# A change to a kernel

A Trainium2 kernel in raw Bass. Each change is traced through the code before it is run; then its result is given, and at the end why.

## The inputs

The reference program's inputs, by name, type and shape:

~~~text
L0_attn_x: float32 [8, 512, 256]
L0_attn_qkv_w: float32 [768, 256]
L0_attn_qkv_b: float32 [768]
L0_attn_w1w: float32 [64, 256]
L0_attn_w2w: float32 [64, 256]
L0_attn_r1w: float32 [64, 256]
L0_attn_r2w: float32 [64, 256]
L0_attn_memv_w: float32 [256, 256]
L0_attn_memv_b: float32 [256]
L0_attn_memg_w: float32 [16, 256]
L0_attn_memg_b: float32 [16]
L0_attn_mem_scale: float32 [16]
L0_attn_iter_mix: float32 []
L0_attn_out_w: float32 [256, 256]
L0_attn_out_b: float32 [256]
L0_attn_decay_logits: float32 [16]
L0_ffn_w1: float32 [4, 256, 1024]
L0_ffn_b1: float32 [4, 1024]
L0_ffn_w2: float32 [4, 1024, 256]
L0_ffn_b2: float32 [4, 256]
L0_ffn_wr: float32 [256, 4]
L0_ffn_br: float32 [4]
~~~

## The kernel

This version passes the check below. Parts that the changes do not touch are left out, as marked.

~~~python
from contextlib import ExitStack
import numpy as np
import concourse.bass as bass
from concourse import mybir
F32, F16, BF16, I32 = mybir.dt.float32, mybir.dt.float16, mybir.dt.bfloat16, mybir.dt.int32
ACT = mybir.ActivationFunctionType
ALU = mybir.AluOpType
AX = mybir.AxisListType
P = 128
B, T, D, H = 8, 512, 256, 16
DH = D // H
KC = D // P
C = T // P
NP2 = H // 2
NL = 6
W_SCALE = 64.0
M_SCALE = 2048.0
# ... lines 18 to 21 left out
COL_END = 1296
LN_EPS = 1e-5
RSQRT_SEED = float(0x5F3759DF)
E, F = 4, 1024
N = B * T
HC = F // P
ROWS = 256
TILES = 2 * N // ROWS + E - 1
TABLE = TILES + 2
EARLY = (2 * (N - T) - E * (ROWS - 1) + ROWS - 1) // ROWS
LATE = TABLE - EARLY
UNROLLED = EARLY - 2
SURE = 2 * (N - 2 * T) // E // ROWS
# ... lines 35 to 41 stand in the diff
    return [
        ("late_maxima", 0), ("scores", 0), ("late_maxima", 1), ("o_tokens", 0), ("scores", 1), ("scores", 2), ("o_tokens", 1),
# ... lines 44 to 104 left out
    def __init__(self, eng, apart=False):
        self.eng, self.apart, self.k, self.product, self.sums, self.turn = eng, apart, None, {}, [], 0
# ... lines 107 to 109 left out
        eng = self.eng
# ... lines 111 to 130 left out
def attention_and_ffn(nc, x_tok, x_tr, w_proj, qk_bias, v_bias, mem_bias, gate_bias, mem_scale, iter_mix, decay_logits, w_out,
                      out_bias, w_route, b_route, w_1, b_1, w_2, b_2, out):
    ctx = ExitStack()
    with ctx:
        sb = lambda name, shape, dt: ctx.enter_context(nc.sbuf_tensor(name, shape, dt))
        ps = lambda name: ctx.enter_context(nc.psum_tensor(name, [P, 512], F32))
        sem = lambda name: ctx.enter_context(nc.semaphore(name))
        dram = lambda name, shape, dt: nc.dram_tensor(name, shape, dt, kind="Internal").ap()
# ... lines 139 to 142 left out
        sums = dram("sums", (N + ROWS, D), F32)
        c_rows = dram("c_rows", (E, D), F32)
        def carve(arena, at, shape, dt):
            size = 4 if dt in (F32, I32) else 2
            n = int(np.prod(shape))
            flat = arena[:, at // 4:at // 4 + n * size // 4]
            flat = flat if dt == F32 else flat.bitcast(dt)
            if len(shape) > 1:
                axes = " ".join(f"a{m}" for m in range(len(shape)))
                flat = flat.rearrange(f"p ({axes}) -> p {axes}", **{f"a{m}": shape[m] for m in range(len(shape))})
            return flat, at + n * size
        arena_a = sb("arena_a", [P, 73728 // 4], F32)
        arena_b = sb("arena_b", [P, 59552 // 4], F32)
# ... lines 156 to 160 left out
        decay_t, at = carve(arena_a, at, (H, 2 * P), F32)
        mv_even, at = carve(arena_a, at, (C, D), F32)
        probs, after_probs = carve(arena_b, 0, (10, T), F32)
        w_stage, _ = carve(arena_b, 0, (KC, COL_END), F32)
        w_hi, at = carve(arena_b, after_probs, (KC, COL_END), F16)
        w_lo, at = carve(arena_b, at, (KC, COL_END), F16)
        x_f, at = carve(arena_b, at, (KC, T), F32)
# ... lines 168 to 171 left out
        qk_parts, at = carve(arena_b, at, (4, 2, T), F16)
        before_v_aug = at
        v_aug, at = carve(arena_b, at, (C, H, 32), F32)
        w_ffn, _ = carve(arena_a, 0, (E * CHUNKS * 2 * CHUNK,), F16)
        w_by_expert = w_ffn.rearrange("p (e w) -> p e w", e=E)
        w_raw, _ = carve(arena_a, 2 * 4 * CHUNK, (E * CHUNKS, CHUNK), F32)
        raw_chunks = lambda n, m=1: w_raw[:, n:n + m, :]
        g_hi, g_lo, xt_hi, xt_lo, rows_x, y_out = ([None, None] for _ in range(6))
        at = 0
# ... lines 181 to 183 left out
        g_32, at = carve(arena_b, at, (4, ROWS), F32)
        assert at <= after_probs
        at = after_probs
# ... lines 187 to 191 left out
        base, at = carve(arena_b, at, (E, D), F32)
        b2_all, at = carve(arena_b, at, (E, D), F32)
        c_sum, at = carve(arena_b, at, (D,), F32)
        tau, at = carve(arena_b, at, (TABLE,), F32)
        over, at = carve(arena_b, at, (TABLE,), F32)
        in_expert, at = carve(arena_b, at, (TABLE,), F32)
        tokens_of, at = carve(arena_b, at, (TABLE,), F32)
        rows_to, at = carve(arena_b, at, (TABLE,), F32)
        wrapped, at = carve(arena_b, at, (TABLE,), F32)
        past, at = carve(arena_b, at, (E - 1, TABLE,), F32)
        b1_now, at = carve(arena_b, at, (2, HC,), F32)
# ... lines 203 to 219 stand in the diff
        mask_ts = sb("mask_ts", [P, T], F32)
        before = sb("before", [P, P], BF16)
# ... lines 222 to 233 left out
        gb = sb("gb", [P, E * HC], F32)
# ... lines 235 to 241 left out
        gelu_warm = sb("gelu_warm", [P, 1], F32)
# ... lines 243 to 246 left out
        lane = sb("lane", [P, C], F32)
        mv_of = [mv_even, sb("mv_odd", [P, C, D], F32)]
        res_of = [sb(f"res{n}", [P, C, ROW], F32) for n in range(2)]
        o_t = sb("o_t", [P, 4, T], F32)
# ... lines 251 to 258 left out
        zs = sb("zs", [P, C, D], F32)
        z_t = sb("z_t", [P, C, KC, P], F32)
        fillers = outer[:, :, :, :].rearrange("p h c e -> p (h c e)")[:, 0:2 * ROW].rearrange("p (m d) -> p m d", m=2)
        decay_back = []
        for home in (zs[:, :, :].rearrange("p c d -> p (c d)"), z_t[:, :, :, :].rearrange("p c k t -> p (c k t)"),
                     mv_of[1][:, :, :].rearrange("p c d -> p (c d)"),
                     outer[:, :, :, :].rearrange("p h c e -> p (h c e)")[:, 2 * ROW:2 * ROW + 8 * P]):
            decay_back.append(home.rearrange("p (h t) -> p h t", h=4))
# ... lines 267 to 272 stand in the diff
            w2_raw.append(in_two(res_of[n][:, :, :].rearrange("p c d -> p (c d)")[:, 0:CHUNK]))
        c_by_quarter = o_t[:, 1, 0:D]
# ... lines 275 to 288 left out
        mean_var = sb("mean_var", [P, C, 2], F32)
        rs = sb("rs", [P, 4, C], F32)
# ... lines 291 to 312 left out
        st_ps = [ps(f"st{n}") for n in range(2)]
# ... lines 314 to 316 left out
        ms_ps = [ps(f"ms{n}") for n in range(2)]
# ... lines 318 to 327 left out
        st_ready, exp_done, pv_done, o_evac = map(sem, ("st_ready", "exp_done", "pv_done", "o_evac"))
        vm_ready, v_done, mv_done, ln_ready, ln_done = map(sem, (
            "vm_ready", "v_done", "mv_done", "ln_ready", "ln_done"))
        pool_chain, dve_chain_n, dve_chain_m, dve_chain_t, dve_chain_o, dve_chain_g, dve_chain_s = map(sem, (
            "pool_chain", "dve_chain_n", "dve_chain_m", "dve_chain_t", "dve_chain_o", "dve_chain_g", "dve_chain_s"))
        sq_done, ninv_done, outer_done, cs_ready, cs_read, memarg_done, memexp_done = map(sem, (
            "sq_done", "ninv_done", "outer_done", "cs_ready", "cs_read", "memarg_done", "memexp_done"))
        ot_ready, ot_read, z_done, zt_ready, zt_done, op_ready, y_done = map(sem, (
            "ot_ready", "ot_read", "z_done", "zt_ready", "zt_done", "op_ready", "y_done"))
        res_in = [sem(f"res_in{n}") for n in range(2)]
        bias_ready, bias_done, mvb_done, norm_ready = map(sem, ("bias_ready", "bias_done", "mvb_done", "norm_ready"))
        var_done, seed_log, seed_done = map(sem, ("var_done", "seed_log", "seed_done"))
        res_done, x1_done, x1_out_s, x1t_ready, x1t_done, lg_ready, lg_done = map(sem, (
            "res_done", "x1_done", "x1_out_s", "x1t_ready", "x1t_done", "lg_ready", "lg_done"))
        rank_in, rank_ready, rank_read, gate_arg, gate_exp, routed, scattered, lg_chain = map(sem, (
            "rank_in", "rank_ready", "rank_read", "gate_arg", "gate_exp", "routed", "scattered", "lg_chain"))
        slot_done, key_const = map(sem, ("slot_done", "key_const"))
        raw_in = [sem(f"raw_in{m}") for m in range(2 * E)]
        whi_done, wlo_done, table_done, table_chain, order_done = map(sem, ("whi_done", "wlo_done", "table_done", "table_chain", "order_done"))
        w2_in = sem("w2_in")
        gb_done, c_ready, c_read, c_out, base_in, base_chain, base_done = map(sem, (
            "gb_done", "c_ready", "c_read", "c_out", "base_in", "base_chain", "base_done"))
        rows_x_in = [sem(f"rows_x_in{n}") for n in range(2)]
# ... lines 351 to 358 stand in the diff
        N_TABLES = (2 * P - 1).bit_length() + (T - 1).bit_length()
# ... lines 360 to 362 left out
        def run(mine, i, ab, c, t):
            at = i if isinstance(i, int) else None
            parts = {"late_maxima": c, "late_maxima_rows": c, "maxima": ab, "maxima_rows": ab, "queries": ab and at != B - 1, "split": ab and at not in (0, B - 1), "tables": at == 0, "turn": at == 1, "first_weights": at == B, "first_expert": at == B - 1,
                     "first_rows": at == B, "load_w2": at == 0, "nothing": at == 1}
            for stage in ("o_tokens", "memory_gates", "z", "z_rows", "projection", "layernorm", "seed", "normalise", "x1_rows", "logits", "gates", "rank"):
# ... lines 368 to 381 left out
        def tail(mine, t, point):
            for stage, n in tail_stages.get((t, point), ()) if isinstance(t, int) else ():
                if stage in mine:
                    mine[stage](n)
        def ffn_schedule(eng, tile, before_late):
# ... lines 387 to 405 stand in the diff
            return (st_ps[0], st_ps[1], sm_ps[0], sm_ps[1])[hc % 4]
# ... lines 407 to 412 stand in the diff
        def _(sp):
            n_of = Counter(sp, apart=True)
            bc = lambda a, n: bass.AP(tensor=a.tensor, offset=0, ap=[[0, P], [1, n]])
            sp.dma_start(h_tmp[:, 0:1], decay_logits).then_inc(small_in, 16)
            sp.dma_start(alpha[:, 0:1], bc(iter_mix, 1)).then_inc(small_in, 16)
            def load_x(b):
                sp.dma_start(x_f[:, :, :], x_tr[:, bass.ds(value(b), 1), :, :].rearrange("p o k t -> p (o k) t")).then_inc(x_in, 16)
# ... lines 420 to 486 left out
            def load_rows(t, par):
                first = sp.value_load(tab_i[0:1, 1, bass.ds(value(t), 1)], min_val=0, max_val=E * REGION - ROWS)
                sp.dma_start(rows_x[par], slots[bass.ds(first, ROWS), :].rearrange("(r p) d -> p r d", p=P)).then_inc(rows_x_in[par], 16)
# ... lines 490 to 554 left out
            def tile(t, par, up, down):
                if up:
                    sp.wait_ge(xt_ready, n_of(t + 1))
                    sp.wait_ge(row_info, n_of(t + 1))
# ... lines 559 to 565 stand in the diff
                sp.wait_ge(table_done, 9)
            sp.wait_ge(st_ready, 40 * B)
            load_weights(2)
# ... lines 569 to 585 stand in the diff
            pool.memset(ident[:, :], 0.0).then_inc(pool_chain, 1)
            pool.memset(mask_st[:, :], 0.0).then_inc(pool_chain, 1)
            pool.memset(mask_ts[:, :], 0.0).then_inc(pool_chain, 1)
            pool.wait_ge(pool_chain, 3)
            pool.affine_select(out=ident[:, :], in_=ident[:, :], compare_op=ALU.not_equal, fill=1.0, base=0,
                               pattern=[[-1, P]], channel_multiplier=1).then_inc(ident_set, 1)
            def split_x(b, par):
                pool.wait_ge(xhi_done, n_of(b + 1))
                pool.tensor_tensor(x_lo[par][:, :, 2:], x_f[:, :, :], x_hi[par][:, :, 2:], ALU.subtract).then_inc(xlo_done, 1)
# ... lines 595 to 658 left out
            def step(i, par, ab, c, t):
                if c:
# ... lines 661 to 714 left out
                    pool.tensor_tensor(mv[:, :, :], mv[:, :, :], mem_b[:, :].unsqueeze(1).broadcast_to([P, C, D]), ALU.add).then_inc(mvb_done, 1)
                if c:
# ... lines 717 to 720 left out
                    pool.tensor_tensor(res[:, :, 0:D], res[:, :, 0:D], out_b[:, :].unsqueeze(1).broadcast_to([P, C, D]), ALU.add).then_inc(res_done, 1)
# ... lines 722 to 732 left out
            pool.wait_ge(c_read, 1)
            for n in range(2):
# ... lines 735 to 741 stand in the diff
                            pool.wait_ge(added, n_of(32 * (t - 1)))
                        n_of.stand(t)
                        pool.indirect_dma_start(sums, bass.IndirectOffsetOnAxis(ap=token_now[:, 1 - par, m:m + 1], axis=0),
                                                y_out[1 - par][:, m, :], None, compute_op=ALU.add).then_inc(added, 16)
                tail(mine, t, 1)
            def before_late():
                pool.wait_ge(x1_out_s, 16 * B)
            base_of_experts()
# ... lines 750 to 759 stand in the diff
            act.preload_act_table_set("natural_log_exp_and_others")
            act.wait_ge(small_in, 32)
            act.activation(h_tmp[:, 1:2], h_tmp[:, 0:1], ACT.Exp, scale=-1.0).then_inc(act_const, 1)
            act.activation(alpha[:, 1:2], alpha[:, 0:1], ACT.Exp, scale=-1.0).then_inc(act_const, 1)
# ... lines 764 to 768 left out
            act.activation(w_hi[:, :, 0:COL_VM], w_stage[:, :, 0:COL_VM], ACT.Copy, scale=W_SCALE).then_inc(w_hi_done, 1)
            def weights(n):
# ... lines 771 to 774 left out
                act.activation(w_ffn[:, 2 * CHUNK * n:2 * CHUNK * n + CHUNK], raw_chunks(n)[:, 0, :], ACT.Copy, scale=W_SCALE).then_inc(whi_done, 1)
            def queries(a, m):
# ... lines 777 to 779 left out
                act.activation(qk_parts[:, m, 0, :], ms_ps[m % 2][:, :], ACT.Identity, bias=qk_b[:, m:m + 1]).then_inc(qk_hi, 1)
# ... lines 781 to 785 left out
            def step(i, par, ab, c, t):
# ... lines 787 to 790 left out
                def values_in(n):
# ... lines 792 to 797 left out
                    act.activation(v_aug[:, n, :, 0:DH], ms_ps[0][:, 0:D].rearrange("p (h d) -> p h d", d=DH), ACT.Copy,
                                   scale=1.0 / W_SCALE).then_inc(v_done, 1)
# ... lines 800 to 805 left out
                def seed(_):
                    act.wait_ge(var_done, n_of(i - 1))
                    act.activation(rs[:, 2, :], rs[:, 0, :], ACT.Ln).then_inc(seed_log, 1)
                    act.wait_ge(seed_log, n_of(i - 1))
                    act.activation(rs[:, 1, :], rs[:, 2, :], ACT.Exp, scale=-0.5).then_inc(seed_done, 1)
# ... lines 811 to 860 left out
                def maxima_rows(b, half_no):
# ... lines 862 to 864 left out
                    act.activation(max_row[:, half_no, :, :], sm_ps[2][0:16, 0:2 * P].rearrange("r (p t) -> r p t", p=2), ACT.Copy,
                                   scale=-1.0 / M_SCALE).then_inc(mrow_done, 1)
# ... lines 867 to 885 left out
            act.activation(w_hi[:, :, COL_VM:], w_stage[:, :, COL_VM:], ACT.Copy, scale=W_SCALE).then_inc(w_hi_done, 1)
# ... lines 887 to 891 left out
            act.activation(gb[:, :], b1_all[:, :, :].rearrange("p e c -> p (e c)"), ACT.Gelu).then_inc(gb_done, 1)
# ... lines 893 to 895 left out
            act.activation(gelu_warm[:, :], gb[:, 0:1], ACT.Gelu)
            def tile(t, par, up, down):
                if up:
                    act.wait_ge(b1_set, n_of(t + 1))
                    for hc in range(HC):
                        act.wait_ge(u_ready, n_of(HC * t + hc + 1))
                        if hc >= 4 or later(t, 1):
# ... lines 903 to 917 stand in the diff
            pe.wait_ge(w_hi_done, 1)
            pe.wait_ge(dve_const, 1)
            def queries_and_keys(a, par, m, out):
                for kc in range(KC):
                    for n, (xs, ws) in enumerate(((x_hi, w_hi), (x_hi, w_lo), (x_lo, w_hi))):
                        last = pe.matmul(out[:, :], ws[:, kc, COL_QK + m * P:COL_QK + (m + 1) * P], xs[par][:, kc, 2:],
                                         start=kc == 0 and n == 0, stop=kc == KC - 1 and n == 2)
                last.then_inc(qk_ready, 1)
            def rows_of(t, par):
                if not later(t, 1):
                    pe.wait_ge(cs_read, 6 * B - 1)
                pe.wait_ge(rows_x_in[par], n_of(16 * half(t) + 16))
                if later(t, 1):
                    pe.wait_ge(xt_lo_s, n_of(t))
                for kc in range(KC):
                    for m in range(2):
                        last = pe.transpose(ms_ps[0][:, kc * ROWS + m * P:kc * ROWS + (m + 1) * P], rows_x[par][:, m, kc * P:(kc + 1) * P], ident[:, :])
                last.then_inc(xt_ready, 1)
            def step(i, par, ab, c, t):
# ... lines 937 to 946 left out
                def project(out, b_par, cols, n_cols, shift, start):
                    for kc in range(KC):
                        for n, (xs, ws) in enumerate(((x_hi, w_hi), (x_hi, w_lo), (x_lo, w_hi))):
                            last = pe.matmul(out, xs[b_par][:, kc, shift:shift + P], ws[:, kc, cols:cols + n_cols],
# ... lines 951 to 1079 left out
                def route(_):
# ... lines 1081 to 1083 left out
                    for n in range(C):
                        for kc in range(KC):
                            last = pe.matmul(out[:, E * n:E * n + E], x1_t[:, n, kc, :], w_r[:, kc, :],
                                             start=n == 0 and kc == 0, stop=kc == KC - 1, skip_group_check=True)
                    last.then_inc(lg_ready, 1)
                def rank(_):
# ... lines 1090 to 1093 left out
                    for n in range(C):
                        last = pe.matmul(out[:, E * (n + 1):E * (C + 1)], ones_b[:, :], taken[:, n:n + 1, :].broadcast_to([P, C - n, E]),
                                         start=False, stop=True, skip_group_check=True)
                    last.then_inc(rank_ready, 1)
                def expert_of_nothing(_):
# ... lines 1099 to 1101 left out
                    for hc in range(HC):
                        for e in range(E):
                            rows = w2_raw[2 * e + hc // 4][:, hc % 4 // 2, D * (hc % 2):D * (hc % 2) + D]
                            last = pe.matmul(pv_ps[32 * e:32 * e + 32, 0:D], gb[:, HC * e + hc:HC * e + hc + 1].broadcast_to([P, 32]), rows,
                                             start=hc == 0, stop=hc == HC - 1, skip_group_check=True)
                    last.then_inc(c_ready, 1)
# ... lines 1108 to 1116 left out
            for m in range(4):
                if m >= 2:
                    pe.wait_ge(qk_lo, m - 1)
                queries_and_keys(0, 0, m, ms_ps[m % 2])
            pe.wait_ge(const_in, 16 * N_CONST_IN)
            for kc in range(KC):
                last = pe.matmul(pv_ps[:, 0:D], v_b[:, kc:kc + 1].broadcast_to([P, P]), w_o[:, kc, :], start=kc == 0, stop=kc == KC - 1)
            last.then_inc(bias_ready, 1)
# ... lines 1125 to 1130 stand in the diff
                        pe.wait_ge(gelu_done, n_of(HC * t + hc - 3))
                    for kc in range(KC):
                        for n, (lo, xs) in enumerate(((0, xt_hi), (0, xt_lo), (1, xt_hi))):
                            at = CHUNK * (2 * kc + lo) + hc * P
                            last = pe.matmul(u_bank(hc)[:, 0:ROWS], w_by_expert[:, up_expert, at:at + P], xs[par][:, kc, :],
                                             start=kc == 0 and n == 0, stop=kc == KC - 1 and n == 2)
                    last.then_inc(u_ready, 1)
                def second_layer(hc):
# ... lines 1139 to 1144 left out
                    for m in range(2):
                        for n, (gs, lo) in enumerate(((g_hi, 0), (g_hi, 1), (g_lo, 0))):
                            last = pe.matmul(y_ps[1 - par][:, m * D:(m + 1) * D], gs[1 - par][:, hc, m * P:(m + 1) * P],
                                             w_by_expert[:, down_expert, at + lo * CHUNK:at + lo * CHUNK + D],
                                             start=hc == 0 and m == 0 and n == 0, stop=hc == HC - 1 and n == 2, skip_group_check=True)
                    if hc == HC - 1:
                        last.then_inc(y_ready, 1)
# ... lines 1152 to 1154 left out
                if up:
                    pe.wait_ge(xt_lo_s, n_of(t + 1))
                    if not later(t, 1):
                        pe.wait_ge(wlo_done, CHUNKS)
                    elif not later(t, SURE + 1) and later(t, SURE):
                        pe.wait_ge(wlo_done, CHUNKS * E)
# ... lines 1161 to 1163 left out
                    up_expert = bass.ds(pe.snap(expert_regs[1], min_val=0, max_val=E - 1), 1)
                for hc in range(HC):
                    if up and hc == 4:
                        pe.reg_load(expert_regs[2], tab_i[0:1, 0, bass.ds(value(t + 1), 1)])
                    if up:
# ... lines 1169 to 1175 stand in the diff
            mine = step(B + 1, 1, False, False, True)
            pe.wait_ge(table_done, 3)
            pe.wait_ge(exp_done, 40 * B)
            pe.wait_ge(mrow_done, 2 * B)
# ... lines 1180 to 1185 stand in the diff
            dve.wait_ge(act_const, 2)
            cnt = [0]
# ... lines 1188 to 1205 left out
            dve.scalar_tensor_tensor(w_lo[:, :, 0:COL_VM], w_stage[:, :, 0:COL_VM], W_SCALE, w_hi[:, :, 0:COL_VM], ALU.mult, ALU.subtract).then_inc(dve_const, 1)
            dve.wait_ge(ident_set, 1)
            dve.tensor_copy(ident_b[:, :], ident[:, :]).then_inc(dve_const, 1)
# ... lines 1209 to 1212 left out
            def deviation(mean_var, rs, k):
                var, y, h, u = (rs[:, n, :] for n in range(4))
                if k == 0:
                    return dve.tensor_scalar(var, mean_var[:, :, 1], LN_EPS, None, ALU.add)
                if k == 1:
                    return dve.tensor_scalar(h.bitcast(I32), var.bitcast(I32), 1, None, ALU.arith_shift_right)
                if k == 2:
                    return dve.tensor_scalar(y.bitcast(I32), h.bitcast(I32), -1.0, RSQRT_SEED, ALU.mult, ALU.add)
                if k == 3:
                    return dve.tensor_scalar(var, var, -0.5, None, ALU.mult)
                if k % 3 == 1:
                    return dve.tensor_tensor(u, y, y, ALU.mult)
                if k % 3 == 2:
                    return dve.tensor_tensor(h, u, var, ALU.mult)
                return dve.scalar_tensor_tensor(y, h, 1.5, y, ALU.add, ALU.mult)
# ... lines 1228 to 1379 left out
            def rows_low(t, par):
                dve.wait_ge(xt_hi_s, n_of(t + 1))
                dve.tensor_tensor(xt_lo[par], ms_ps[0][:, :].rearrange("p (k t) -> p k t", k=KC), xt_hi[par], ALU.subtract).then_inc(xt_lo_s, 1)
            def step(i, par, ab, c, t):
# ... lines 1384 to 1580 left out
                run({"first_weights": weights, "first_expert": first_expert,
# ... lines 1582 to 1584 left out
                     "memory_scores": lambda _: memory_scores(i - 2), "memory_gates": lambda _: gates(i - 2),
                     "first_rows": lambda _: rows_low(0, 0), "o_tokens": o_out, "z": z}, i, ab, c, t)
            for m in range(4):
                queries(0, m)
            dve.wait_ge(bias_ready, 1)
            dve.tensor_tensor(out_b[:, :], out_b[:, :], pv_ps[:, 0:D], ALU.add).then_inc(bias_done, 1)
# ... lines 1591 to 1596 stand in the diff
                if later(t, 2):
                    dve.wait_ge(gelu_done, n_of(HC * (t - 1)))
                dve.tensor_copy(b1_now[:, par, :].unsqueeze(1), b1_all[:, expert_of(t), :]).then_inc(b1_set, 1)
            def tile(t, par, up, down):
# ... lines 1601 to 1617 stand in the diff
                            dve.wait_ge(y_ready, n_of(t - 1))
                        dve.wait_ge(gelu_done, n_of(HC * t + hc + 1))
# ... lines 1620 to 1635 stand in the diff
                        dve.wait_ge(base_done, 1)
                    if later(t, 3):
                        dve.wait_ge(added, n_of(32 * (t - 2)))
                    expert, y = expert_of(t - 1), y_out[1 - par]
# ... lines 1640 to 1642 left out
                    for m in range(2):
                        dve.wait_ge(y_read, n_of(2 * (t - 1) + m + 1))
# ... lines 1645 to 1685 stand in the diff
    import numpy as np
# ... lines 1687 to 1690 left out
    w = np.concatenate([qkv_w[order], qkv_w[2 * D:], i["L0_attn_memv_w"], i["L0_attn_w1w"], i["L0_attn_r1w"], i["L0_attn_w2w"],
                        i["L0_attn_r2w"], i["L0_attn_memg_w"]], axis=0)
    by_part = lambda a: np.ascontiguousarray(np.asarray(a).reshape(KC, P, -1).transpose(1, 0, 2))
# ... lines 1694 to 1705 left out
def kernel(**inputs):
# ... lines 1707 to 1710 left out
    nc = bacc.Bacc("TRN2", target_bir_lowering=False, num_devices=1)
    arrays, args = {}, []
# ... lines 1713 to 1719 stand in the diff
~~~

## The check

Each version is built for the chip and then run in the instruction-level simulator with its race detector on. The run must end, and the outputs must be finite and agree with the reference within bounds. A version can fail by a data race, a semaphore race, a deadlock, NaN or inf, wrong values, a read of memory that it has not written, or a refusal by the build. The simulator fills memory that was never written with NaN and refuses most reads of bytes that still belong to an earlier tile.

## Change 1, to the kernel above

~~~diff
--- before.py
+++ after.py
@@ -35,7 +35,10 @@
 REGION = ROWS + N
 ROW = D + 4
 BLOCKS = N // P
-GROUPS = [(0, 8), (8, 16), (16, 24), (24, 28), (28, BLOCKS)]
+KEPT = 2
+FIRST_KEPT = TILES - KEPT
+KEPT_BLOCKS = KEPT * ROWS // P
+GROUPS = [(0, 8), (8, 20), (20, BLOCKS), (BLOCKS, BLOCKS + KEPT_BLOCKS)]
 CHUNK = 1024
 CHUNKS = 4
 def stages_of_a_step():
@@ -203,17 +206,23 @@
         gate_now, at = carve(arena_b, at, (2, 2,), F32)
         gate_part, at = carve(arena_b, at, (3, 2,), F32)
         token_now, at = carve(arena_b, at, (2, 2,), I32)
-        bst_f, at = carve(arena_b, at, (BLOCKS, 6), F32)
-        mean_var_f, at = carve(arena_b, at, (BLOCKS, 2), F32)
-        rs_f, at = carve(arena_b, at, (4, BLOCKS), F32)
-        shift_f, at = carve(arena_b, at, (BLOCKS,), F32)
+        ALL_BLOCKS = BLOCKS + KEPT_BLOCKS
+        bst_f, at = carve(arena_b, at, (ALL_BLOCKS, 6), F32)
+        mean_var_f, at = carve(arena_b, at, (ALL_BLOCKS, 2), F32)
+        rs_f, at = carve(arena_b, at, (4, ALL_BLOCKS), F32)
+        shift_f, at = carve(arena_b, at, (ALL_BLOCKS,), F32)
+        token_kept, at = carve(arena_b, at, (KEPT, ROWS // P), I32)
+        aside, at = carve(arena_b, at, (KEPT, ROWS // P), F32)
+        place_kept, at = carve(arena_b, at, (KEPT, ROWS // P), F32)
+        token_out, at = carve(arena_b, at, (KEPT, ROWS // P), I32)
         n_tok, at = carve(arena_b, at, (E,), I32)
         n_int, at = carve(arena_b, at, (E,), I32)
         starts, at = carve(arena_b, at, (E + 1,), F32)
         full, at = carve(arena_b, at, (E,), F32)
         early, at = carve(arena_b, at, (E,), F32)
         assert at <= before_v_aug
-        fin, at = carve(arena_a, 0, (BLOCKS, D), F32)
+        same, at = carve(arena_a, 4 * E * CHUNKS * CHUNK, (KEPT_BLOCKS, KEPT * ROWS), F32)
+        assert at <= 73728
         ident = sb("ident", [P, P], F32)
         ident_b = sb("ident_b", [P, P], BF16)
         mask_st = sb("mask_st", [P, P], BF16)
@@ -267,6 +276,18 @@
         flat_outer = outer[:, :, :, :].rearrange("p h c e -> p (h c e)")
         flat_probs, _ = carve(arena_b, 0, (10 * T,), F32)
         in_two = lambda home: home.rearrange("p (a t) -> p a t", a=2)
+        blocks_of = lambda home, n: home.rearrange("p (n d) -> p n d", d=D)[:, 0:n, :]
+        homes = [(0, blocks_of(o_t[:, :, :].rearrange("p a t -> p (a t)"), 8)), (8, blocks_of(flat_outer[:, 0:12 * D], 12)), (20, zs[:, :, :]),
+                 (24, blocks_of(z_t[:, :, :, :].rearrange("p c k t -> p (c k t)"), 4)), (28, mv_of[1][:, :, :])]
+        rows_kept = res_of[0]
+        def fin(n):
+            if n >= BLOCKS:
+                return rows_kept[:, n - BLOCKS, 0:D]
+            first, home = [h for h in homes if h[0] <= n][-1]
+            return home[:, n - first, :]
+        def home_of(n):
+            return len(homes) if n >= BLOCKS else len([h for h in homes if h[0] <= n]) - 1
+        GROUPS_IN_ORDER = [0, 1, 2, 3]
         w2_raw = [in_two(flat_outer[:, 2 * ROW + CHUNK:2 * ROW + 2 * CHUNK]), in_two(pts[:, :, :, :, :].rearrange("p a h c d -> p (a h c d)")),
                   in_two(flat_probs[:, 6 * T:8 * T]), in_two(flat_probs[:, 8 * T:10 * T]), in_two(mv_even.rearrange("p c d -> p (c d)")), o_t[:, 1::2, :]]
         for n in range(2):
@@ -351,8 +372,12 @@
         xt_ready, xt_hi_s, xt_lo_s, row_info, u_ready, gelu_done, ghi_done, hid_done = map(sem, (
             "xt_ready", "xt_hi_s", "xt_lo_s", "row_info", "u_ready", "gelu_done", "ghi_done", "hid_done"))
         y_ready, y_read, yg_done, added, b1_set, f_chain = map(sem, ("y_ready", "y_read", "yg_done", "added", "b1_set", "f_chain"))
-        fin_in = [sem(f"fin_in{n}") for n in range(len(GROUPS))]
-        fin_stats, fin_chain, fin_done, fin_done_pool, out_s = map(sem, ("fin_stats", "fin_chain", "fin_done", "fin_done_pool", "out_s"))
+        fin_in = [sem(f"fin_in{n}") for n in range(len(homes))]
+        fin_done = [sem(f"fin_done{n}") for n in range(len(homes) + 1)]
+        fin_stats, fin_chain, fin_var, fin_seed, fin_ready, out_s = map(sem, (
+            "fin_stats", "fin_chain", "fin_var", "fin_seed", "fin_ready", "out_s"))
+        kept_chain, kept_set, kept_rows_ready, same_done, kept_moved, kept_y_ready, kept_sum = map(sem, (
+            "kept_chain", "kept_set", "kept_rows_ready", "same_done", "kept_moved", "kept_y_ready", "kept_sum"))
         N_CONST_IN = 10
         N_ROWS_IN = 10
         JH = NP2 // 2
@@ -387,19 +412,25 @@
             for t in range(UNROLLED):
                 tile(t, t % 2, True, t > 0)
             before_late()
-            with eng.Fori(0, (TILES - UNROLLED) // 2) as k:
+            with eng.Fori(0, (FIRST_KEPT - UNROLLED) // 2) as k:
                 tile(Count(k, 2, UNROLLED), UNROLLED % 2, True, True)
                 tile(Count(k, 2, UNROLLED + 1), 1 - UNROLLED % 2, True, True)
+            for t in range(FIRST_KEPT, TILES):
+                tile(t, t % 2, True, True)
             tile(TILES, TILES % 2, False, True)
         def place_of(n):
             return (n + C - 1) % C
-        def of_pool(blocks):
-            return [n for n in blocks if n % 4 == 3]
-        def of_act(blocks):
-            return [n for n in blocks if n % 4 != 3]
+        def engine_of(n):
+            if n >= BLOCKS:
+                return "act" if n % 2 else "dve"
+            if n >= 20:
+                return ("act", "pool", "act", "dve")[n % 4]
+            return "pool" if n % 4 == 3 else "act"
+        def blocks_for(engine, g):
+            return [n for n in range(*GROUPS[g]) if engine_of(n) == engine]
         def half(t):
             return t // 2 if isinstance(t, int) else Count(t.k, t.a // 2, t.b // 2)
-        assert UNROLLED % 2 and not (TILES - UNROLLED) % 2
+        assert UNROLLED % 2 and not (FIRST_KEPT - UNROLLED) % 2 and KEPT == 2
         def ms_bank(i, n):
             return ms_ps[1 if isinstance(i, int) and i == B + 1 else n % 2]
         def u_bank(hc):
@@ -407,6 +438,8 @@
         maxima_blocks = (((0, 3, 0),), ((1, 3, 0),), ((0, 2, 0), (0, 0, 3 * P)), ((1, 2, 0), (1, 0, 3 * P)), ((0, 1, 0), (1, 1, 2 * P)))
         def later(i, n):
             return (i if isinstance(i, int) else i.b) >= n
+        def kept(t):
+            return isinstance(t, int) and t >= FIRST_KEPT
         def before_end(i, n):
             return not isinstance(i, int) or i + n < B
         @block.sync
@@ -559,7 +592,8 @@
                     if not later(t, SURE - 1) and later(t, SURE - 2):
                         sp.wait_ge(scattered, 128 * (B - 1))
                         sp.wait_ge(table_done, 6)
-                    load_rows(t + 2, par)
+                    if not kept(t):
+                        load_rows(t + 2, par)
                     tail(mine, t, 0)
             def before_late():
                 sp.wait_ge(scattered, 128 * B)
@@ -569,17 +603,17 @@
             mine = {"load_weights": load_weights, "store": lambda _: store(B - 1, 1)}
             ffn_schedule(sp, tile, before_late)
             for n in range(2):
-                sp.wait_ge(rows_x_in[n], 16 * ((TILES + 3 - n) // 2))
+                sp.wait_ge(rows_x_in[n], 16 * ((TILES + 1 - n) // 2))
             sums_by_block = sums[0:N, :].rearrange("(c p) d -> p c d", p=P)
-            out_by_block = out.rearrange("(c p) d -> p c d", p=P)
-            sp.wait_ge(added, 32 * TILES)
-            for g, (first, end) in enumerate(GROUPS):
-                sp.dma_start(fin[:, first:end, :], sums_by_block[:, first:end, :]).then_inc(fin_in[g], 16)
-            for first, end in GROUPS:
-                sp.wait_ge(fin_done, len(of_act(range(end))))
-                sp.wait_ge(fin_done_pool, len(of_pool(range(end))))
-                sp.dma_start(out_by_block[:, first:end, :], fin[:, first:end, :]).then_inc(out_s, 16)
-            sp.wait_ge(out_s, 16 * len(GROUPS))
+            out_by_block = out[0:N, :].rearrange("(c p) d -> p c d", p=P)
+            sp.wait_ge(added, 32 * FIRST_KEPT)
+            for n, (first, home) in enumerate(homes):
+                sp.dma_start(home, sums_by_block[:, first:first + home.shape[1], :]).then_inc(fin_in[n], 16)
+            for n in range(len(homes)):
+                first, home = homes[n]
+                sp.wait_ge(fin_done[n], home.shape[1])
+                sp.dma_start(out_by_block[:, first:first + home.shape[1], :], home).then_inc(out_s, 16)
+            sp.wait_ge(out_s, 16 * len(homes))
         @block.gpsimd
         def _(pool):
             n_of = Counter(pool)
@@ -735,7 +769,7 @@
                 load_residual(n, n)
             schedule(pool, step)
             def tile(t, par, up, down):
-                if down:
+                if down and not kept(t - 1):
                     for m in range(2):
                         pool.wait_ge(yg_done, n_of(2 * (t - 1) + m + 1))
                         if m == 0 and later(t, 2):
@@ -750,10 +784,41 @@
             pool.wait_ge(x1_out_s, 16 * (B - 1))
             mine = {"scatter": lambda _: scatter(B + 1, 1)}
             ffn_schedule(pool, tile, before_late)
-            for g, (first, end) in enumerate(GROUPS):
-                pool.wait_ge(fin_chain, 14 * (g + 1))
-                for n in of_pool(range(first, end)):
-                    pool.tensor_scalar(fin[:, n, :], fin[:, n, :], rs_f[:, 1, n:n + 1], shift_f[:, n:n + 1], ALU.mult, ALU.add).then_inc(fin_done_pool, 1)
+            def places_of_kept_rows():
+                pool.wait_ge(same_done, KEPT_BLOCKS + 1)
+                for k in range(KEPT):
+                    x = rows_x[(FIRST_KEPT + k) % 2]
+                    beyond = (aside, place_kept)[k][:, 0, :]
+                    pool.tensor_scalar(beyond, x[:, :, D], float(N), None, ALU.is_ge).then_inc(kept_chain, 1)
+                pool.wait_ge(kept_chain, 2)
+                pool.tensor_tensor(aside[:, 1, :], aside[:, 1, :], place_kept[:, 0, :], ALU.max).then_inc(kept_chain, 1)
+                pool.wait_ge(kept_chain, 3)
+                for k in range(KEPT):
+                    x = rows_x[(FIRST_KEPT + k) % 2]
+                    pool.tensor_scalar(place_kept[:, k, :], lane[:, 2 * k:2 * k + 2], float(N), None, ALU.add).then_inc(kept_chain, 1)
+                    pool.wait_ge(kept_chain, 4 + 4 * k)
+                    pool.tensor_tensor(place_kept[:, k, :], place_kept[:, k, :], x[:, :, D], ALU.subtract).then_inc(kept_chain, 1)
+                    pool.wait_ge(kept_chain, 5 + 4 * k)
+                    pool.tensor_tensor(place_kept[:, k, :], place_kept[:, k, :], aside[:, k, :], ALU.mult).then_inc(kept_chain, 1)
+                    pool.wait_ge(kept_chain, 6 + 4 * k)
+                    pool.tensor_tensor(place_kept[:, k, :], place_kept[:, k, :], x[:, :, D], ALU.add).then_inc(kept_chain, 1)
+                pool.wait_ge(kept_chain, 3 + 4 * KEPT)
+                pool.tensor_copy(token_out[:, :, :], place_kept[:, :, :]).then_inc(kept_chain, 1)
+            pool.wait_ge(kept_set, KEPT)
+            pool.wait_ge(added, 32 * FIRST_KEPT)
+            for n in range(KEPT_BLOCKS):
+                pool.indirect_dma_start(rows_kept[:, n, 0:D], None, sums, bass.IndirectOffsetOnAxis(ap=token_kept[:, n // 2, n % 2:n % 2 + 1], axis=0)).then_inc(kept_moved, 16)
+            places_of_kept_rows()
+            for g in GROUPS_IN_ORDER:
+                for n in blocks_for("pool", g):
+                    pool.wait_ge(fin_ready, GROUPS_IN_ORDER.index(g) + 1)
+                    pool.tensor_scalar(fin(n), fin(n), rs_f[:, 1, n:n + 1], shift_f[:, n:n + 1], ALU.mult, ALU.add).then_inc(fin_done[home_of(n)], 1)
+            pool.wait_ge(kept_chain, 4 + 4 * KEPT)
+            pool.wait_ge(fin_done[len(homes)], KEPT_BLOCKS)
+            pool.wait_ge(out_s, 16 * len(homes))
+            for n in range(KEPT_BLOCKS):
+                pool.indirect_dma_start(out, bass.IndirectOffsetOnAxis(ap=token_out[:, n // 2, n % 2:n % 2 + 1], axis=0), rows_kept[:, n, 0:D], None).then_inc(kept_moved, 16)
+            pool.wait_ge(kept_moved, 32 * KEPT_BLOCKS)
         @block.scalar
         def _(act):
             n_of = Counter(act)
@@ -903,15 +968,26 @@
                             act.wait_ge(hid_done, n_of(HC * t + hc - 3))
                         act.activation(g_32[:, hc % 4, :], u_bank(hc)[:, 0:ROWS], ACT.Gelu, bias=b1_now[:, par, hc:hc + 1],
                                        scale=1.0 / W_SCALE).then_inc(gelu_done, 1)
-                        if hc == 4:
+                        if hc == 4 and t != TILES - 1:
                             rows_high(t + 1, 1 - par)
                         if hc in (3, 7):
                             tail(mine, t, hc // 4)
             ffn_schedule(act, tile, lambda: None)
-            for g, (first, end) in enumerate(GROUPS):
-                act.wait_ge(fin_chain, 14 * (g + 1))
-                for n in of_act(range(first, end)):
-                    act.activation(fin[:, n, :], fin[:, n, :], ACT.Identity, bias=shift_f[:, n:n + 1], scale=rs_f[:, 1, n:n + 1]).then_inc(fin_done, 1)
+            def seed(g):
+                first, end = GROUPS[g]
+                at = GROUPS_IN_ORDER.index(g) + 1
+                act.wait_ge(fin_var, at)
+                act.activation(rs_f[:, 2, first:end], rs_f[:, 0, first:end], ACT.Ln).then_inc(fin_seed, 1)
+                act.wait_ge(fin_seed, 2 * at - 1)
+                act.activation(rs_f[:, 1, first:end], rs_f[:, 2, first:end], ACT.Exp, scale=-0.5).then_inc(fin_seed, 1)
+            def scaled(g):
+                for n in blocks_for("act", g):
+                    act.wait_ge(fin_ready, GROUPS_IN_ORDER.index(g) + 1)
+                    act.activation(fin(n), fin(n), ACT.Identity, bias=shift_f[:, n:n + 1], scale=rs_f[:, 1, n:n + 1]).then_inc(fin_done[home_of(n)], 1)
+            act.activation(gelu_warm[:, :], gb[:, 0:1], ACT.Exp)
+            for g in GROUPS_IN_ORDER:
+                seed(g)
+                scaled(g)
         @block.tensor
         def _(pe):
             n_of = Counter(pe)
@@ -1125,6 +1201,21 @@
             pe.wait_ge(w_hi_done, 2)
             pe.wait_ge(dve_const, 4)
             schedule(pe, step)
+            def kept_tokens_to_rows():
+                for n in range(KEPT_BLOCKS):
+                    token_col = rows_x[(FIRST_KEPT + n // 2) % 2][:, n % 2, D:D + 1]
+                    last = pe.matmul(ms_ps[1][:, n * P:(n + 1) * P], token_col.broadcast_to([P, P]), ident[:, :], start=n == 0, stop=n == KEPT_BLOCKS - 1,
+                                     skip_group_check=True)
+                last.then_inc(kept_rows_ready, 1)
+            def kept_sums():
+                pe.wait_ge(same_done, KEPT_BLOCKS)
+                for k in range(KEPT):
+                    pe.wait_ge(yg_done, 2 * (FIRST_KEPT + k + 1))
+                    for n in range(2):
+                        for to in range(KEPT_BLOCKS):
+                            last = pe.matmul(st_ps[to // 2][:, to % 2 * D:(to % 2 + 1) * D], same[:, 2 * k + n, to * P:(to + 1) * P], y_out[(FIRST_KEPT + k) % 2][:, n, :],
+                                             start=k == 0 and n == 0 and to % 2 == 0, stop=k == KEPT - 1 and n == 1, skip_group_check=True)
+                last.then_inc(kept_y_ready, 1)
             def tile(t, par, up, down):
                 def first_layer(hc):
                     if hc >= 4 or later(t, 1):
@@ -1169,7 +1260,9 @@
                         first_layer(hc)
                     if down:
                         second_layer(hc)
-                    if up and hc == 3:
+                    if up and hc == 3 and t == TILES - 1:
+                        kept_tokens_to_rows()
+                    elif up and hc == 3:
                         rows_of(t + 1, 1 - par)
                     if up and hc in (1, 5):
                         tail(mine, t, hc // 4)
@@ -1180,6 +1273,7 @@
             expert_regs = [pe.alloc_register(f"expert_{n}") for n in ("before", "now", "next")]
             pe.reg_load(expert_regs[2], tab_i[0:1, 0, 0:1])
             ffn_schedule(pe, tile, lambda: pe.wait_ge(table_done, 9))
+            kept_sums()
         @block.vector
         def _(dve):
             n_of = Counter(dve)
@@ -1591,6 +1685,8 @@
             schedule(dve, step)
             mine = step(B + 1, 1, False, False, True)
             NF = 5
+            def links_of(t):
+                return NF * t - (t - FIRST_KEPT + 1) if kept(t) else NF * t
             def expert_of(t):
                 return bass.ds(dve.value_load(tab_i[0:1, 2, bass.ds(value(t), 1)], min_val=0, max_val=E - 1), 1)
             def bias_for(t, par):
@@ -1601,17 +1697,23 @@
                 def row_gates():
                     dve.wait_ge(rows_x_in[par], n_of(16 * half(t) + 16))
                     x, at = rows_x[par], bass.ds(value(t), 1)
-                    if later(t, 2):
-                        dve.wait_ge(added, n_of(32 * (t - 1)))
-                    dve.tensor_copy(token_now[:, par, :], x[:, :, D]).then_inc(f_chain, 1)
+                    if kept(t):
+                        dve.tensor_copy(token_kept[:, t - FIRST_KEPT, :], x[:, :, D]).then_inc(kept_set, 1)
+                    else:
+                        if later(t, 2):
+                            dve.wait_ge(added, n_of(32 * (t - 1)))
+                        dve.tensor_copy(token_now[:, par, :], x[:, :, D]).then_inc(f_chain, 1)
                     dve.tensor_scalar(gate_part[:, 0, :], x[:, :, D + 3], tab_f[:, 0, at], None, ALU.is_equal).then_inc(f_chain, 1)
                     dve.tensor_scalar(gate_part[:, 2, :], lane[:, 0:2], tab_f[:, 2, at], None, ALU.is_ge).then_inc(f_chain, 1)
-                    dve.wait_ge(f_chain, n_of(NF * t + 3))
+                    dve.wait_ge(f_chain, n_of(links_of(t) + 3))
                     dve.tensor_tensor(gate_part[:, 1, :], gate_part[:, 0, :], x[:, :, D + 2], ALU.mult).then_inc(f_chain, 1)
-                    dve.wait_ge(f_chain, n_of(NF * t + 4))
+                    dve.wait_ge(f_chain, n_of(links_of(t) + 4))
                     dve.tensor_tensor(gate_part[:, 1, :], gate_part[:, 1, :], x[:, :, D + 1], ALU.add).then_inc(f_chain, 1)
-                    dve.wait_ge(f_chain, n_of(NF * t + 5))
+                    dve.wait_ge(f_chain, n_of(links_of(t) + 5))
                     dve.tensor_tensor(gate_now[:, par, :], gate_part[:, 1, :], gate_part[:, 2, :], ALU.mult).then_inc(row_info, 1)
+                def kept_tokens_beside(n):
+                    dve.wait_ge(kept_rows_ready, 1)
+                    dve.tensor_scalar(same[:, n, :], ms_ps[1][:, :], rows_x[(FIRST_KEPT + n // 2) % 2][:, n % 2, D:D + 1], None, ALU.is_equal).then_inc(same_done, 1)
                 if up:
                     for hc in range(HC):
                         if hc == 0 and later(t, 2):
@@ -1620,16 +1722,26 @@
                         dve.tensor_copy(g_hi[par][:, hc, :], g_32[:, hc % 4, :]).then_inc(ghi_done, 1)
                         dve.wait_ge(ghi_done, n_of(HC * t + hc + 1))
                         dve.tensor_tensor(g_lo[par][:, hc, :], g_32[:, hc % 4, :], g_hi[par][:, hc, :], ALU.subtract).then_inc(hid_done, 1)
-                        if hc == 4:
-                            rows_low(t + 1, 1 - par)
-                        if hc == 5:
-                            bias_for(t + 1, 1 - par)
-                        if hc == 6:
-                            row_gates()
+                        if t == TILES - 1:
+                            if hc == 1:
+                                row_gates()
+                            if hc >= 4:
+                                kept_tokens_beside(hc - 4)
+                        else:
+                            if hc == 4:
+                                rows_low(t + 1, 1 - par)
+                            if hc == 5:
+                                bias_for(t + 1, 1 - par)
+                            if hc == 6:
+                                row_gates()
                         if hc == 3 and not later(t, SURE) and later(t, SURE - 1):
                             dve.wait_ge(table_done, 6)
                         if hc in (3, 7):
                             tail(mine, t, hc // 4)
+                if not up:
+                    dve.wait_ge(same_done, KEPT_BLOCKS)
+                    dve.tensor_reduce(aside[:, 1, :], same[:, 2:4, 0:ROWS], AX.X, ALU.max).then_inc(same_done, 1)
+                    statistics(0)
                 if down:
                     dve.wait_ge(y_ready, n_of(t))
                     if not later(t, 2):
@@ -1645,41 +1757,54 @@
                         if m == 0:
                             dve.wait_ge(row_info, n_of(t))
                         dve.tensor_scalar(y[:, m, :], y[:, m, :], gate_now[:, 1 - par, m:m + 1], None, ALU.mult).then_inc(yg_done, 1)
+            def kept_rows():
+                dve.wait_ge(kept_moved, 16 * KEPT_BLOCKS)
+                dve.wait_ge(kept_y_ready, 1)
+                for k in range(KEPT):
+                    rows = rows_kept[:, 2 * k:2 * k + 2, 0:D]
+                    dve.tensor_tensor(rows, st_ps[k][:, :].rearrange("p (m d) -> p m d", d=D), rows, ALU.add).then_inc(kept_sum, 1)
+            def statistics(g):
+                first, end = GROUPS[g]
+                for n in range(first, end):
+                    if n >= BLOCKS:
+                        dve.wait_ge(kept_sum, (n - BLOCKS) // 2 + 1)
+                    else:
+                        dve.wait_ge(fin_in[home_of(n)], 16)
+                    dve.bn_stats(bst_f[:, n, :], fin(n)).then_inc(fin_stats, 1)
+                for n in range(first, end):
+                    dve.wait_ge(fin_stats, first + n + 1)
+                    dve.bn_aggr(mean_var_f[:, n, :], bst_f[:, n, :]).then_inc(fin_stats, 1)
+                dve.wait_ge(fin_stats, 2 * end)
+                dve.tensor_scalar(rs_f[:, 0, first:end], mean_var_f[:, first:end, 1], LN_EPS, None, ALU.add).then_inc(fin_var, 1)
+            def deviations(g):
+                first, end = GROUPS[g]
+                at = GROUPS_IN_ORDER.index(g) + 1
+                var, y, h, u = (rs_f[:, n, first:end] for n in range(4))
+                dve.wait_ge(fin_seed, 2 * at)
+                dve.tensor_tensor(u, y, y, ALU.mult).then_inc(fin_chain, 1)
+                dve.wait_ge(fin_chain, 3 * at - 2)
+                dve.scalar_tensor_tensor(h, u, -0.5, var, ALU.mult, ALU.mult).then_inc(fin_chain, 1)
+                dve.wait_ge(fin_chain, 3 * at - 1)
+                dve.scalar_tensor_tensor(y, h, 1.5, y, ALU.add, ALU.mult).then_inc(fin_chain, 1)
+                dve.wait_ge(fin_chain, 3 * at)
+                dve.scalar_tensor_tensor(shift_f[:, first:end], mean_var_f[:, first:end, 0], -1.0, y, ALU.mult, ALU.mult).then_inc(fin_ready, 1)
+            def scaled(g):
+                for n in blocks_for("dve", g):
+                    dve.wait_ge(fin_ready, GROUPS_IN_ORDER.index(g) + 1)
+                    dve.tensor_scalar(fin(n), fin(n), rs_f[:, 1, n:n + 1], shift_f[:, n:n + 1], ALU.mult, ALU.add).then_inc(fin_done[home_of(n)], 1)
             dve.wait_ge(table_done, 3)
             bias_for(0, 0)
             ffn_schedule(dve, tile, lambda: dve.wait_ge(table_done, 9))
-            def statistics(g):
-                first, end = GROUPS[g]
-                for n in range(first, end):
-                    if n == first:
-                        dve.wait_ge(fin_in[g], 16)
-                    dve.bn_stats(bst_f[:, n, :], fin[:, n, :]).then_inc(fin_stats, 1)
-                    yield
-                for n in range(first, end):
-                    dve.wait_ge(fin_stats, first + n + 1)
-                    dve.bn_aggr(mean_var_f[:, n, :], bst_f[:, n, :]).then_inc(fin_stats, 1)
-                    yield
-            def deviations(g):
-                first, end = GROUPS[g]
-                mean_var, rs = mean_var_f[:, first:end, :], rs_f[:, :, first:end]
-                for k in range(14):
-                    if k == 0:
-                        dve.wait_ge(fin_stats, 2 * end)
-                    else:
-                        dve.wait_ge(fin_chain, 14 * g + k)
-                    if k < 13:
-                        deviation(mean_var, rs, k).then_inc(fin_chain, 1)
-                    else:
-                        dve.scalar_tensor_tensor(shift_f[:, first:end], mean_var[:, :, 0], -1.0, rs[:, 1, :], ALU.mult, ALU.mult).then_inc(fin_chain, 1)
-                    yield
-            for _ in statistics(0):
-                pass
-            for g in range(len(GROUPS)):
-                following = statistics(g + 1) if g + 1 < len(GROUPS) else iter(())
-                for _ in deviations(g):
-                    next(following, None)
-                for _ in following:
-                    pass
+            deviations(0)
+            statistics(1)
+            deviations(1)
+            statistics(2)
+            kept_rows()
+            deviations(2)
+            scaled(2)
+            statistics(3)
+            deviations(3)
+            scaled(3)
 _INS = ["x_tok", "x_tr", "w_proj", "qk_bias", "v_bias", "mem_bias", "gate_bias", "mem_scale", "iter_mix", "decay_logits", "w_out", "out_bias",
         "w_route", "b_route", "w_1", "b_1", "w_2", "b_2"]
 def lay_out(i):
@@ -1713,7 +1838,7 @@
     for name in _INS:
         arrays[name] = np.ascontiguousarray(laid[name])
         args.append(nc.dram_tensor(name, arrays[name].shape, mybir.dt.from_np(arrays[name].dtype), kind="ExternalInput").ap())
-    args.append(nc.dram_tensor("out", (N, D), F32, kind="ExternalOutput").ap())
+    args.append(nc.dram_tensor("out", (N + KEPT * ROWS, D), F32, kind="ExternalOutput").ap())
     attention_and_ffn(nc, *args)
     result = run_bass_kernel_spmd(nc, [arrays], core_ids=[0])
-    return result.results[0]["out"].reshape(B, T, D)
+    return result.results[0]["out"][0:N].reshape(B, T, D)
~~~

### Trace

**Step 1. Inventory of the diff.**
- Constants: `KEPT = 2`, `FIRST_KEPT`, `KEPT_BLOCKS`, and `GROUPS` with a fourth group for the kept blocks.
- Arena_b: the `_f` buffers grow to 36 blocks; `token_kept`, `aside`, `place_kept`, `token_out` are new. Arena_a: `fin` goes, `same` arrives.
- `homes`, `fin(n)`, `rows_kept = res_of[0]`.
- Semaphores: `fin_in` and `fin_done` per home, plus `fin_var`, `fin_seed`, `fin_ready`, `kept_*`, `same_done`.
- Schedule: the loop ends at `FIRST_KEPT`; two tiles are unrolled after it.
- SP: no row load in kept tiles; loads and stores by home.
- Pool: no scatter-add for kept tiles; a gather, places, scaling, then a scatter to `out`.
- ACT: no `rows_high(35)`; `seed` and `scaled`.
- PE: `kept_tokens_to_rows` into `ms_ps[1]`, `kept_sums` into `st_ps`.
- DVE: `links_of`, moved `row_gates`, `kept_tokens_beside`, new statistics and deviations.
- `out` gets N + 512 rows.

**Step 2. Numbers.** TILES = 32 + 3 = 35, FIRST_KEPT = 33, EARLY = 6403 // 256 = 25, UNROLLED = 23. The loop makes (33 − 23) / 2 = 5 trips, tiles 23 to 32; 33, 34 and the down-only 35 follow. Parities are 1, 0, 1. The assert holds. SURE = 6, so its branches do not fire again.

**Step 3. Row loads.** Tile t loads t + 2 unless kept, so tile 32 loads 34 and nothing loads 35. Parity 0 gets 18 loads, parity 1 gets 17. SP waits `16 * ((TILES + 1 - n) // 2)`: 36 // 2 = 18 and 35 // 2 = 17. Both match. The rows of tiles 33 and 34 therefore stay in `rows_x[1]` and `rows_x[0]` for later reads.

**Step 4. Skipped preparation of tile 35.** PE skips `rows_of(35)`, ACT `rows_high(35)`, DVE `rows_low(35)` and `bias_for(35)`. Does a wait still want them? At t = 34 the visible waits are `xt_ready` 35, `xt_lo_s` 35, `b1_set` 35; the producers for tiles 0 to 34 give 35 each. Tile 35 has `up` False. PE still loads an expert register from table column 35, inside TABLE = 37.

**Step 5. `f_chain`.** After tile 32 the count is 165. Tile 33 puts out two scalars, so it must wait for 167: `links_of(33)` = 165 − 1 = 164, plus 3 is 167. Then 168 and 169. Tile 34 starts at 169 and needs 171: 170 − 2 + 3 = 171. Exact. `row_gates` at hc 1 writes `gate_now[:, 0]`, whose last reader is the down part of tile 33, earlier on DVE and covered by DVE's own `ghi_done` waits in tile 34 ahead of `row_gates`.

**Step 6. `added`.** Pool adds tiles 0 to 32, the last in tile 33: 33 × 32 = 1056. DVE in tile 34 wants 32 × 32, in tile 35 wants 32 × 33 = 1056. SP and pool want 1056. `y_out[1]` receives tile 33 and `y_out[0]` tile 34; no later write touches either.

**Step 7. Token rows.** `token_col.broadcast_to([P, P])` against `ident` gives out[i, j] = token[j] for 128 columns, four blocks filling 512 columns of `ms_ps[1]`. Only n = 0 starts; the other columns find clear bits and overwrite, as the Trainium skill's PSUM page states for flags without `first_mm`. Is the bank in use as `y_ps`? The lines that define `y_ps` are left out. Rows use `ms_ps[0]` and `u_bank` uses others. PE has already waited for `rows_x_in[0]` in `rows_of(34)`.

**Step 8. `same`.** Bytes 65536 to 65536 + 4 × 512 × 4 = 73728, exactly the arena. It lies past `w_ffn` (16 × 2048 × 2 = 65536 bytes) and overlaps the raw weight chunks 14 and 15. PE waited `wlo_done` at CHUNKS * E around tile 6, and DVE writes `same` only behind `kept_rows_ready`. DVE at hc 4 waits for PE's hc 3, which needs nothing from DVE's hc 4 of that tile. No cycle.

**Step 9. `kept_sums`.** It waits `same_done` 4, then `yg_done` 68 and 70. The fourth `same` comes after `gelu_done` for hc 7 of tile 34, so ACT has finished with both `st_ps` banks. Starts are at `to` 0 and 2, one per bank; `to` 1 and 3 land on cleared bits. No second start occurs at k = 1. DVE reads the banks after `kept_y_ready`.

**Step 10. Duplicates.** A token in both tiles gets both contributions in both rows. `aside[:, 1]` is the maximum over tile 33's columns for tile 34's rows, so the second copy goes to N + lane. Filler rows with token ≥ N do the same. Lanes 0 to 511 give rows up to N + 511, inside `out`. The scatter writes whole finished rows, and the four destination sets stay disjoint when tokens within a tile are unique.

**Step 11. Pool chain.** Two compares give 2, the max 3. k = 0: 4, 5, 6, 7; k = 1 waits 8, 9, 10 and ends at 11; the copy waits 11 and makes 12, which is `4 + 4 * KEPT`. Pool waits `same_done` 5 before touching `aside`, and 5 is the reduction. `place_kept[:, 0]` is overwritten only after the max at 3.

**Step 12. Cycle in tile 35?** DVE runs `statistics(0)` before the down part, waiting for `fin_in[0]`. SP sends that after `added` 1056, which needs `yg_done` 66, given in tile 33. Nothing there needs DVE's tile 35.

**Step 13. Final chain.** `fin_stats`: group g starts at 2 × first, and `first + n + 1` is right for 8, 20 and 32. `fin_var` 1, ACT makes `fin_seed` 1 and 2, DVE waits 2; `fin_chain` 1, 2, 3, then `fin_ready`. ACT's `seed(1)` comes after `scaled(0)`, whose `fin_ready` 1 precedes `statistics(1)` on DVE. For group 2, `kept_rows` waits `kept_moved` 64, the full count of four gathers. For group 3, `kept_sum` 1 and 2 precede the reads. The Newton step (1.5 − 0.5·var·y²)·y is right.

**Step 14. Homes.** Sizes are 8, 12, 4, 4, 4 blocks; `o_t`, `zs`, `z_t`, `mv_of[1]` fit exactly. The shape of `outer` is left out, so its 3072 floats cannot be summed. `fin_done[n]` waits for the home's whole block count from all engines; `fin_done[5]` gets 32 and 34 from DVE, 33 and 35 from ACT: 4. The home loads come after 1056 adds, which follow the attention work through `scattered`.

**Step 15. Output order.** The scatter waits `out_s` 80, so the stale rows are overwritten afterwards. The last wait is 128 on `kept_moved`: 64 + 64. The gather and SP's loads only read `sums`.

**Step 16. Filler rows of `sums`.** The gather may read rows N and up. Who first writes them is in lines left out. A NaN there would stay in its own row, since the matmul takes only `y_out`, and that row goes to a discarded part of `out`; a check on intermediate values could still object.

**Step 17. Weighing.** No fault follows from the printed lines. The riskiest new access is the scatter into `out` over rows SP also stores, closed by `pool.wait_ge(out_s, 16 * len(homes))`. The remaining doubts are `y_ps`, the size of `outer` and the filler rows. The forecast is a pass.

Verdict before the run: it passes the check (chance of passing: 80 in 100).

### Result

The version was refused by the build.

~~~text
AssertionError: tensor_tensor on nc.gpsimd: max with in0 dt.float32, in1 dt.float32 and out dt.float32 has no Pool-engine datapath: with a floating-point out the Pool engine runs only pow, or add, subtract and mult on floating-point inputs (neuron-cc: NCC_IBIR766 "the Pool engine only supports pow/add/subtract/mult for float TensorTensor", or NCC_IXCG966 / NCC_IXCG083 when in0 is a 32- or 64-bit integer); use nc.vector.tensor_tensor
  line 1842, in kernel: attention_and_ffn(nc, *args)
  line 617, in attention_and_ffn: @block.gpsimd
  line 811, in _: places_of_kept_rows()
  line 794, in places_of_kept_rows: pool.tensor_tensor(aside[:, 1, :], aside[:, 1, :], place_kept[:, 0, :], ALU.max).then_inc(kept_chain, 1)
~~~

## Trying a fix

The build refuses line 794, the third instruction of `places_of_kept_rows`: `pool.tensor_tensor` with `ALU.max` on float32 `aside[:, 1, :]` and `place_kept[:, 0, :]`. For a float output Pool runs only pow, add, subtract and mult there. The change added this line. It merges two flags of tile 34's rows: a token already in tile 33, from the `tensor_reduce`, and a token at or past N, from `is_ge`. Both can be 1, and the flag later multiplies N + lane − token, so a bare add giving 2 would misplace the row. A repair needs a 0-or-1 union from allowed operations: add, then `is_ge` against 0.5, a `tensor_scalar` form Pool already built here. That inserts one `kept_chain` link, so every later wait rises by one. The other printed Pool `tensor_tensor` calls use add, subtract or mult.

~~~diff
--- before.py
+++ after.py
@@ -792,16 +792,18 @@
                     pool.tensor_scalar(beyond, x[:, :, D], float(N), None, ALU.is_ge).then_inc(kept_chain, 1)
                 pool.wait_ge(kept_chain, 2)
-                pool.tensor_tensor(aside[:, 1, :], aside[:, 1, :], place_kept[:, 0, :], ALU.max).then_inc(kept_chain, 1)
+                pool.tensor_tensor(aside[:, 1, :], aside[:, 1, :], place_kept[:, 0, :], ALU.add).then_inc(kept_chain, 1)
                 pool.wait_ge(kept_chain, 3)
+                pool.tensor_scalar(aside[:, 1, :], aside[:, 1, :], 0.5, None, ALU.is_ge).then_inc(kept_chain, 1)
+                pool.wait_ge(kept_chain, 4)
                 for k in range(KEPT):
                     x = rows_x[(FIRST_KEPT + k) % 2]
                     pool.tensor_scalar(place_kept[:, k, :], lane[:, 2 * k:2 * k + 2], float(N), None, ALU.add).then_inc(kept_chain, 1)
-                    pool.wait_ge(kept_chain, 4 + 4 * k)
+                    pool.wait_ge(kept_chain, 5 + 4 * k)
                     pool.tensor_tensor(place_kept[:, k, :], place_kept[:, k, :], x[:, :, D], ALU.subtract).then_inc(kept_chain, 1)
-                    pool.wait_ge(kept_chain, 5 + 4 * k)
+                    pool.wait_ge(kept_chain, 6 + 4 * k)
                     pool.tensor_tensor(place_kept[:, k, :], place_kept[:, k, :], aside[:, k, :], ALU.mult).then_inc(kept_chain, 1)
-                    pool.wait_ge(kept_chain, 6 + 4 * k)
+                    pool.wait_ge(kept_chain, 7 + 4 * k)
                     pool.tensor_tensor(place_kept[:, k, :], place_kept[:, k, :], x[:, :, D], ALU.add).then_inc(kept_chain, 1)
-                pool.wait_ge(kept_chain, 3 + 4 * KEPT)
+                pool.wait_ge(kept_chain, 4 + 4 * KEPT)
                 pool.tensor_copy(token_out[:, :, :], place_kept[:, :, :]).then_inc(kept_chain, 1)
             pool.wait_ge(kept_set, KEPT)
@@ -814,5 +816,5 @@
                     pool.wait_ge(fin_ready, GROUPS_IN_ORDER.index(g) + 1)
                     pool.tensor_scalar(fin(n), fin(n), rs_f[:, 1, n:n + 1], shift_f[:, n:n + 1], ALU.mult, ALU.add).then_inc(fin_done[home_of(n)], 1)
-            pool.wait_ge(kept_chain, 4 + 4 * KEPT)
+            pool.wait_ge(kept_chain, 5 + 4 * KEPT)
             pool.wait_ge(fin_done[len(homes)], KEPT_BLOCKS)
             pool.wait_ge(out_s, 16 * len(homes))
~~~

Add and `is_ge` leave no refused Pool operation in the printed lines, and 0, 1 or 2 becomes 0, 1 or 1. The chain now runs 1 to 4, then 5 to 8 for k = 0, 9 to 12 for k = 1, and the copy makes 13, which the scatter awaits. No space is added. The build stopped early, so a later refusal, a race or a filler row of `sums` may still show; a pass is nonetheless more likely than not. Chance of passing: 70 in 100.

The patched version passed the check.

The run confirms that the build accepts add followed by `is_ge`, and that the recounted chain ends without a race and with right values; the patched version was not run on a chip. The patch cures the fault for the check: tile 34's flag is still the 0-or-1 union. It gives up no part of the change and costs one Pool instruction with its link. No printed line shows another place to mend.

## Why change 1 failed

The limit belongs to engine, form and operand type together, and it comes from the build's message. The two `is_ge` compares just before got past the builder, because the limit concerns the two-tensor form. Before the change, the printed Pool `tensor_tensor` calls kept to `ALU.subtract` and `ALU.add`, which the engine has for float operands.

On a chip. The build refuses this version, so no program exists and nothing reaches a chip.

The trace in hindsight. Step 11 went wrong. It read "Two compares give 2, the max 3" and counted the semaphore, but never asked whether Pool can execute `ALU.max` on two float tensors. The maximum named in step 10 is computed by `dve.tensor_reduce` with `ALU.max`; that one is on the vector engine, and the patched version keeps it. Step 17 carried the omission on: it found no fault and named the scatter into `out` as the riskiest new access.

The printed code held the prompt for the check: the F32 carves of `aside` and `place_kept` give the dtype, and the calls outside the change show no max on two tensors on Pool. That makes the combination suspect without proving it illegal; the rule itself had to be known.

The recounts in steps 2, 3, 5, 6, 8 and 15 hold, and so does step 11's count of the chain as it then stood. The doubts in step 17, about `y_ps`, `outer` and the filler rows, have no bearing on this refusal. The patch does not touch those places, and the patched version passes the check.

To carry over. When a change adds a Pool `tensor_tensor`, check the operation together with the operand dtypes against what that engine has: with a floating-point out only pow, or add, subtract and mult on floating-point inputs, are accepted. A max used as OR then either moves to `nc.vector.tensor_tensor`, as the message proposes, with waits between the engines, or is rewritten on Pool, for instance as an add followed by a compare, or as one minus the product of the complements.
